# A change to a kernel

A Trainium2 kernel in raw Bass. Each change is traced through the code before it is run; then its result is given, and at the end why.

## The inputs

The reference program's inputs, by name, type and shape:

~~~text
x: float32 [8, 128, 128]
ctx_768: float32 [8, 77, 96]
L0_xattn_q_w: float32 [128, 128]
L0_xattn_q_b: float32 [128]
L0_xattn_kv_w: float32 [96, 256]
L0_xattn_kv_b: float32 [256]
L0_xattn_proj_w: float32 [128, 128]
L0_xattn_proj_b: float32 [128]
L0_ffn_norm_scale: float32 [128]
L0_ffn_wg: float32 [128, 16]
L0_ffn_bg: float32 [16]
L0_ffn_w1: float32 [16, 128, 256]
L0_ffn_b1: float32 [16, 256]
L0_ffn_w2: float32 [16, 128, 128]
L0_ffn_b2: float32 [16, 128]
L1_xattn_Wq: float32 [128, 1024]
L1_xattn_Wk: float32 [96, 1024]
L1_xattn_Wv: float32 [96, 1024]
L1_xattn_Wo: float32 [1024, 128]
L1_xattn_bo: float32 [128]
L1_ffn_Wr: float32 [128, 8]
L1_ffn_br: float32 [8]
L1_ffn_W1: float32 [8, 128, 512]
L1_ffn_b1: float32 [8, 512]
L1_ffn_W2: float32 [8, 512, 128]
L1_ffn_b2: float32 [8, 128]
~~~

## The kernel

This version passes the check below. Parts that the changes do not touch are left out, as marked.

~~~python
from contextlib import ExitStack
import numpy as np
import concourse.bass as bass
from concourse import mybir
ALU = mybir.AluOpType
ACT = mybir.ActivationFunctionType
F32 = mybir.dt.float32
I32 = mybir.dt.int32
U32 = mybir.dt.uint32
AX_X = mybir.AxisListType.X
B = 8
T = 128
D = 128
M = 77
DC = 96
NH = 16
HD = (8, 64)
VW = 32
NG = 4
GH = NH // NG
GM = GH * M
E = (16, 8)
TOPK = (4, 1)
REGION = 8
UNIT = (2, 1)
CAND = tuple(REGION // u for u in UNIT)
UNITS = tuple(B * TOPK[n] // UNIT[n] + E[n] for n in range(2))
EXTRA = UNITS[0] - E[0] - 1
LEAD = 8
ORDER = [("fixed", e) for e in range(LEAD)]
for _n in range(E[0] - LEAD):
    ORDER += [("extra", _n), ("fixed", LEAD + _n)]
ORDER += [("extra", _n) for _n in range(E[0] - LEAD, EXTRA)]
EXTRA_1 = B * T // 128 - 1
ORDER_1 = [("fixed", e) for e in range(E[1])] + [("extra", n) for n in range(EXTRA_1)]
NT = (EXTRA, EXTRA_1)
RES = ((0, 4), (4, 8), (8, 10), (10, 13), (13, 16))
FF = (128, 512)
WCOL = (2 * 128 + 128 + 2, 512 + 512 + 4 + 128)
EPS = 1e-5
WARM = (9, 8)
SLOT_WARM = 2
RAW = B - 2
BOTH = ((0, 7), (1, 0), (1, 6))
LOOP_WARM = (6, 6)
LIMIT = 7.0
ALPHA = 1.702
GATE_LIMIT = float(np.float32(LIMIT / (1.0 + np.exp(-ALPHA * LIMIT))))
RING = 4
NOWHERE = float(B * T)
LAG_H, LAG_HS, LAG_Y = (2, 1), 3, (4, 2)
META = 8
ROW = D + META
C_ID = 0
C_QB = C_ID + 128
C_KB = C_QB + 1
C_HEAD = C_KB + 2
C_NH = C_HEAD + 4
C_FIRST = C_NH + 1
C_LT = C_FIRST
C_ONE = C_LT + 128
C_IOTA = C_ONE + 128
C_RB = C_IOTA + 48
C_PL = C_RB + 16
C_PL_W = 3 + 16
C_RS = C_PL + 2 * C_PL_W
C_SUM = C_RS + 16
C_STD = C_SUM + 128
C_TOK = C_STD + 2
C_PAD = C_TOK + B
C_ALL = C_PAD + len(ORDER_1)
def shape_constants(q_b, kv_b):
    c = np.zeros((128, C_ALL), np.float32)
    c[:, C_QB] = q_b
    c[:, C_KB:C_KB + 2] = kv_b.reshape(2, 128).T
    p = np.arange(128)
    c[:, C_ID:C_ID + 128] = np.eye(128)
    c[:, C_LT:C_LT + 128] = p[:, None] < p[None, :]
    c[:, C_ONE:C_ONE + 128] = 1
    c[:, C_IOTA:C_IOTA + 48] = np.arange(48)
    c[:, C_HEAD:C_HEAD + 4] = (p[:, None] % 32) // 8 == np.arange(4)[None, :]
    c[0, C_RB:C_RB + 16] = np.arange(16) * REGION * 128
    for layer in range(2):
        o = C_PL + layer * C_PL_W
        e, t = p // CAND[layer], p % CAND[layer]
        c[:, o] = np.where(t == 0, 1e9, 128 * UNIT[layer] * t + REGION * 128 * e)
        c[:, o + 1] = REGION * e + UNIT[layer] * t - REGION * E[layer]
        c[:, o + 2] = e
        c[:, o + 3:o + 3 + E[layer]] = 128 * UNIT[layer] * (e[:, None] < np.arange(E[layer])[None, :])
    c[:, C_RS:C_RS + 16] = 256 * (np.arange(16) - 15)
    c[:, C_NH] = -0.5
    c[:, C_STD:C_STD + 2] = 0.5, -0.5
    c[:, C_PAD:C_PAD + len(ORDER_1)] = 128 * np.arange(len(ORDER_1)) + p[:, None]
    c[:, C_TOK:C_TOK + B] = 128 * np.arange(B) + p[:, None] - NOWHERE
    for j in range(GH):
        c[:, C_SUM + 40 * j:C_SUM + 40 * j + 8] = 1
    return c
def head_rows():
    c = np.zeros((128, GH, M), np.float32)
    for p in range(128):
        if p % 32 < GH:
            c[p, p % 32] = 1
    return c
FIRST = ((0, 1), (1, 4), (4, 8))
K0_BANK = ("T0", "T1", "T0")
XT0_BANK = ("S2", "M", "M")
Q0_BANK = ("S3", "O", "M")
KEYS_T = ("S2", "S3", "T0", "T1")
BANK = ({"xnT": "M", "u": "O", "logits": "M", "proj": "M", "rank": "M"},
        {"xnT": "O", "pv": "OM", "logits": "O", "proj": "M", "rank": "O"})
LAST = {("xnT", 0, 0): "T0", ("xnT", 1, 0): "T0", ("rank", 4, 0): "S0", ("xnT", 5, 0): "S1", ("logits", 5, 0): "S0", ("pv", 7, 1): "S2", ("proj", 7, 0): "S3",
        ("rank", 5, 0): "S0", ("xnT", 6, 0): "S1", ("logits", 6, 0): "M", ("xnT", 7, 0): "T0", ("rank", 6, 0): "S1",
        ("logits", 7, 0): "T1", ("rank", 7, 0): "S0"}
def bank_of(what, layer, b, n=0):
    if layer and (what, b, n) in LAST:
        return LAST[what, b, n]
    return BANK[layer]["pv"][n] if what == "pv" else BANK[layer][what]
def values_in(b):
    return (2 * b + 4, 2 * b + 5) if 0 < b < 4 else ()
def extras_at(p):
    return [m for m in range(EXTRA) if RING + (3 * m + 1) // 2 == p]
def plan_banks():
    job, count, next_key = {}, {}, [0]
    def use(bank, *what):
        count[bank] = count.get(bank, 0) + 1
        job[(bank, *what)] = count[bank]
    for n in range(3):
        use(K0_BANK[n], "k0", n)
    use("O", "v0", 0)
    use("M", "v0", 1)
    use("S2", "xT0", 0)
    use("S3", "q0", 0)
    use("M", "xT0", 1)
    use("M", "vbias")
    use("O", "q0", 1)
    use("M", "xT0", 2)
    def scores(layer, b):
        for g in range(NG):
            use(f"S{g}", "scores", layer, b, g)
    def maps(half, part=range(8)):
        for c in part:
            for k in range(2):
                use(map_bank(half, c, k), "map", half, c, k)
    def values(start, count):
        for n in range(start, start + count):
            use(v1_bank(n), "v1", n)
    def product(what, layer, b, n=0):
        use(bank_of(what, layer, b, n), what, layer, b, n)
    def transposed(layer, b, g):
        use(f"T{g % 2}", "pT", layer, b, g)
    def key_products(count):
        for n in range(next_key[0], next_key[0] + count):
            use(key_bank(n), "k1", n)
        next_key[0] += count
    def attention_0():
        for i in range(B):
            use("S0", "scores", 0, i, 0)
            use("S2", "scores", 0, i, 1)
            if i == 2:
                use("M", "q0", 2)
            if 0 <= i - 3 < B - 4:
                product("rank", 0, i - 3)
            if 0 <= i - 1:
                product("u", 0, i - 1)
            if 0 <= i - 2:
                product("xnT", 0, i - 2)
            use("S0", "nmT", i)
            if 0 <= i - 2:
                product("logits", 0, i - 2)
            for g in range(NG):
                use(KEYS_T[g], "keysT", i, g)
            if i >= B - 2:
                product("rank", 0, i - 2)
            if 0 <= i - 1:
                product("proj", 0, i - 1)
        key_products(2)
        product("xnT", 0, B - 2)
        use("T1", "sums", B - 1)
        product("u", 0, B - 1)
        product("logits", 0, B - 2)
        product("rank", 0, B - 2)
        product("proj", 0, B - 1)
        key_products(1)
        product("xnT", 0, B - 1)
        key_products(1)
        product("logits", 0, B - 1)
        key_products(2)
        product("rank", 0, B - 1)
# ... lines 189 to 238 left out
    def fill_in(n):
        key_products(1)
        values(n, 1)
# ... lines 242 to 255 left out
    def base(layer):
        for n in range(2):
            use(f"T{n}", "gT", layer, n)
        for n in range(2):
            use(f"T{n}", "b2", layer, n)
# ... lines 261 to 267 left out
    def units_1():
        for p in range(len(ORDER_1)):
            use(f"T{p % 2}", "x1", p)
            use(hbank(p, 0), "h1", p, 0)
            use(hbank(p, 1), "h1", p, 1)
            use(ybank(p), "y1", p)
# ... lines 274 to 280 left out
def hbank(p, half):
    return f"S{2 * (p % 2) + half}"
def ybank(p):
    return ("O", "M")[p % 2]
def v1_bank(n):
    if n >= 12:
        return ("T0", "T1", "S0", "S1")[n - 12]
    return ("T1", "O")[n % 2] if n >= 6 else ("O", "M")[n % 2]
def map_bank(half, c, k):
    if half and c >= 6:
        return (("O", "M"), ("T0", "T1"))[c - 6][k]
    return (("S0", "S1"), ("S2", "S3"), ("T0", "T1"))[(8 * half + c) % 3][k]
def key_bank(n):
    return ("S0", "S1", "S2", "S3", "T0", "T1")[n % 6]
def build(nc, x, ctxT, cst, ind, q_w, kv_w, proj_w, proj_b, norm_s, wg, bg, wp0, b2_0,
# ... lines 296 to 298 left out
    xs_dram = nc.dram_tensor("dispatched", [rows, ROW], F32, kind="Internal").ap()
    ys_dram = nc.dram_tensor("expert_out", [len(ORDER) * UNIT[0] * 128, D], F32, kind="Internal").ap()
    out_rows = out.rearrange("b t d -> (b t) d")
    with ExitStack() as ctx:
        def sb(name, shape, dt=F32):
            return ctx.enter_context(nc.sbuf_tensor(name, shape, dt))
        def sem(name):
            return ctx.enter_context(nc.semaphore(name))
        bank_S = ctx.enter_context(nc.psum_tensor("bank_S", [128, NG, 512], F32))
        bank = {f"S{g}": bank_S[:, g, :] for g in range(NG)}
        bank |= {n: ctx.enter_context(nc.psum_tensor(f"bank_{n}", [128, 512], F32)) for n in ("T0", "T1", "O", "M")}
        filled = {n: sem(f"filled_{n}") for n in bank}
        freed = {n: sem(f"freed_{n}") for n in bank}
        C = sb("C", [128, C_ALL])
        ident = C[:, C_ID:C_ID + 128]
        before = C[:, C_LT:C_LT + 128]
        ones = C[:, C_ONE:C_ONE + 128]
        X = sb("X", [128, B, D])
        XB = sb("XB", [128, B, D])
        XR = sb("XR", [128, B, D])
        rows_in = sb("rows_in", [128, B, ROW])
        XN = rows_in[:, :, 0:D]
        row_data = rows_in[:, :, D:ROW]
        X2 = sb("X2", [128, B, D])
        XA = sb("XA", [128, B, D])
        ctx_sb = sb("ctx_sb", [DC, B * M])
        qw_sb = sb("qw_sb", [128, 128])
        qb_sb = C[:, C_QB:C_QB + 1]
        kvb_sb = C[:, C_KB:C_KB + 2]
        kbm = sb("kbm", [128, GH])
        vb_bc = sb("vb_bc", [128, 128])
        pbv = sb("pbv", [128, 128])
        pw_sb = sb("pw_sb", [128, 128])
        pb_sb = sb("pb_sb", [128, 128])
        ns_sb = sb("ns_sb", [128, 128])
        wg_sb = sb("wg_sb", [128, 16])
        bg_sb = sb("bg_sb", [128, 16])
        b20_sb = sb("b20_sb", [16, 128])
        Wq_sb = sb("Wq_sb", [128, 8, 128])
        Wk_sb = sb("Wk_sb", [DC, 1024])
        Wv_sb = sb("Wv_sb", [DC, 1024])
        Wo_sb = sb("Wo_sb", [128, 8, 128])
        bo_sb = sb("bo_sb", [128, 128])
        Wr_sb = sb("Wr_sb", [128, 8])
        br_sb = sb("br_sb", [128, 8])
        wr_l, br_l = (wg_sb, Wr_sb), (bg_sb, br_sb)
        K1 = sb("K1", [128, 8, B * M])
        late = sb("late", [128, B * NH * HD[1]])
        V1 = late[0:M, :].rearrange("p (b h d) -> p b h d", b=B, h=NH)
        wd = late[:, 0:EXTRA * WCOL[0]].rearrange("p (u c) -> p u c", c=WCOL[0])
        wd1 = late[:, 0:EXTRA_1 * WCOL[1]].rearrange("p (u c) -> p u c", c=WCOL[1])
        W = sb("W", [128, B * NH * M])
        A1 = W[:].rearrange("p (b h m) -> p b h m", b=B, h=NH)
        o_q = GH * B * M
        o_i = o_q + B * T
        o_kv = o_i + GM
        o_v = E[1] * WCOL[1] - B * NH * VW
        KX0 = W[:, 0:o_q].rearrange("p (j m) -> p j m", j=GH)
        QT0 = W[:, o_q:o_i]
        ind_sb = W[:, o_i:o_kv]
        kvw_sb = W[0:DC, o_kv:o_kv + 256]
        V0 = W[0:M, o_v:o_v + B * NH * VW].rearrange("p (b h d) -> p b h d", b=B, h=NH)
        w0 = W[:, 0:E[0] * WCOL[0]].rearrange("p (u c) -> p u c", c=WCOL[0])
        w1 = W[:, 0:E[1] * WCOL[1]].rearrange("p (u c) -> p u c", c=WCOL[1])
        XT1 = sb("XT1", [128, 128])
        loop_in = sb("loop_in", [128, max(8 * ROW + 1024, len(ORDER_1) * ROW)])
        XT0 = loop_in[:, 0:B * T]
        scratch = sb("scratch", [128, 2 * NG * GM])
        P = scratch[:].rearrange("p (s g c) -> p s g c", s=2, g=NG)
        PT = sb("PT", [M, NG, GH * 128])
        negmax = sb("negmax", [128, NG, GH])
        PT0 = (PT[:], scratch[0:M, 0:NG * GH * 128].rearrange("p (g c) -> p g c", g=NG))
        NM = sb("NM", [128, 2, NG, 32])
        NMT = sb("NMT", [128, 128])
        recip = sb("recip", [128, NG, GH])
        psum = sb("psum", [128, 2, NG, GH])
        RS = sb("RS", [128, 128])
        OS = sb("OS", [128, 2, NH * 64])
        OT = sb("OT", [128, 8, 128])
        XNT = sb("XNT", [128, 128])
        zeros = sb("zeros", [128, ROW])
        warm = sb("warm", [128, 512], mybir.dt.bfloat16)
        st6 = sb("st6", [128, B, 6])
        mv = sb("mv", [128, B, 2])
        var_eps = sb("var_eps", [128, B, 2])
        rstd = sb("rstd", [128, B, 2])
        res_a = sb("res_a", [128, B])
        res_b = sb("res_b", [128, B])
        lg = sb("lg", [128, B, 16])
        top8 = sb("top8", [128, B, 8])
        idx8 = sb("idx8", [128, 8], U32)
        which = sb("which", [128, B, 4])
        rank_in = sb("rank_in", [128, B, 4])
        row_base = sb("row_base", [128, B, 4])
        vdif = sb("vdif", [128, B, 8])
        vexp = sb("vexp", [128, B, 8])
        vsum = sb("vsum", [128, B])
        vrec = sb("vrec", [128, B])
        gates = sb("gates", [128, B, 4])
        hot = sb("hot", [128, B, 4, 16])
        mask = sb("mask", [128, B, 16])
        mcum = sb("mcum", [128, B, 16])
        prod = sb("prod", [128, 2, 4, 16])
        slot_u = sb("slot_u", [128, B, 4], U32)
        gfp = sb("gfp", [128, B, 4, 16])
        gf = sb("gf", [128, B, 16])
        mexp = sb("mexp", [128, 64])
        act_c = sb("act_c", [128, 1])
        act_bc = sb("act_bc", [128, 128])
        pos_c = sb("pos_c", [128, 1])
        ohj = sb("ohj", [128, 48])
        table = sb("table", [1, 96], I32)
        pad_row = sb("pad_row", [128, len(ORDER_1)])
        token = sb("token", [128, len(ORDER_1)], U32)
        region_shift = sb("region_shift", [128, 16])
        red = sb("red", [128, B, 4])
        yslot = sb("yslot", [128, B, 4], U32)
        gfT = OT[0:16, :, :].rearrange("p c t -> p (c t)")
        G = sb("G", [128, 2, 4, 128])
        xin = loop_in[:, 0:8 * ROW].rearrange("p (u d) -> p u d", d=ROW)
        xeT = loop_in[:, 8 * ROW:8 * ROW + 1024].rearrange("p (u t) -> p u t", t=128)
        xin_1 = loop_in[:, 0:len(ORDER_1) * ROW].rearrange("p (u d) -> p u d", d=ROW)
        row_in = xin_1[:, :, D:ROW]
        xeT_1 = OT[:, 0:RING, :]
        ha, hb = (scratch[:, 512 * n:512 * n + 512].rearrange("p (u t) -> p u t", u=4) for n in range(2))
        hs = OS[:, 0, :].rearrange("p (u t) -> p u t", u=8)
        h1 = (ha, hb)
        y_sum = scratch[:, 1024:1280].rearrange("p (n d) -> p n d", n=2)
        rows_out = hs
        yo = OS[:, 1, :].rearrange("p (u t) -> p u t", u=8)
        act_in = sb("act_in", [128, 1])
        ld_x = [sem(f"ld_x{n}") for n in range(len(FIRST))]
        ld_cst = sem("ld_cst")
        ld_rest = sem("ld_rest")
        ld_a = sem("ld_a")
        ld_b = sem("ld_b")
        ld_k = sem("ld_k")
        ld_c = sem("ld_c")
        dve_step = sem("dve_step")
        pool_step = sem("pool_step")
        ones_v = sem("ones_v")
        zero_set = sem("zero_set")
        warm_ready = sem("warm_ready")
        zeroed = [sem(f"zeroed{n}") for n in range(REGION + 1)]
        xb_ready = sem("xb_ready")
        ln_stats = sem("ln_stats")
        ln_rstd = sem("ln_rstd")
        xa_ready = sem("xa_ready")
        max_ready = sem("max_ready")
        p_ready = sem("p_ready")
        nm_zeroed = sem("nm_zeroed")
        kbm_ready = sem("kbm_ready")
        vb_ready = sem("vb_ready")
        xnp_ready = sem("xnp_ready")
        res_ready = sem("res_ready")
        residual = sem("residual")
        rt_stats = sem("rt_stats")
        rt_rstd = sem("rt_rstd")
        xn_ready = sem("xn_ready")
        vdif_ready = sem("vdif_ready")
        vexp_ready = sem("vexp_ready")
        mask_ready = sem("mask_ready")
        cum_ready = sem("cum_ready")
        raw_ready = sem("raw_ready")
        slot_ready = sem("slot_ready")
        scattered = [sem(f"scattered{n}") for n in range(2)]
        gf_ready = sem("gf_ready")
        mexp_ready = sem("mexp_ready")
        act_ready = sem("act_ready")
        ohj_ready = sem("ohj_ready")
        yslot_ready = sem("yslot_ready")
        base_ready = sem("base_ready")
        gathered = [sem(f"gathered{n}") for n in range(2)]
        gathered_first = [sem(f"gathered_first{k}") for k in range(TOPK[0])]
        combined = sem("combined")
        x_in = [[sem(f"x_in{n}_{q}") for q in range((RING, len(ORDER_1))[n])] for n in range(2)]
        w_in = [[sem(f"w_in{n}_{q}") for q in range(NT[n])] for n in range(2)]
        w_res = [sem(f"w_res{g}") for g in range(len(RES))]
        w_res1 = [sem(f"w_res1_{e}") for e in range(E[1])]
        token_set = sem("token_set")
        words_zeroed = sem("words_zeroed")
        dif_ready = sem("dif_ready")
        exp_ready = sem("exp_ready")
        gate_set = sem("gate_set")
        xr_ready = sem("xr_ready")
        row_ready = sem("row_ready")
        row_out = [sem(f"row_out{q}") for q in range(8)]
        bias_res = sem("bias_res")
        bias_dyn = sem("bias_dyn")
        gate_ready = sem("gate_ready")
        gate_cut = sem("gate_cut")
        hb_ready = sem("hb_ready")
        hs_ready = sem("hs_ready")
        y_out = [sem(f"y_out{q}") for q in range(RING)]
        def J(b, *what):
            return job[(b, *what)]
        def product(what, layer, b, n=0):
            bk = bank_of(what, layer, b, n)
            return bk, J(bk, what, layer, b, n)
        def chosen(layer, b):
            return hot[:, b, 0, 0:E[1]] if layer else mask[:, b, :]
        def count_before(b, e):
            return mcum[:, b - 1, 0:e] if b else C[:, C_RB:C_RB + e]
        def tbank(q):
            return f"T{q % 2}"
        def weights_of(p):
            kind, n = ORDER[p]
            return w0[:, n, :] if kind == "fixed" else wd[:, n, :]
        def weights_1(p):
            kind, n = ORDER_1[p]
            return w1[:, n, :] if kind == "fixed" else wd1[:, n, :]
        def res_group(e):
            return [g for g, (lo, hi) in enumerate(RES) if lo <= e < hi][0]
        block = ctx.enter_context(nc.Block())
        @block.sync
        def _(sp):
            xv = x.rearrange("b t d -> t b d")
            sp.dma_start(X[:, 0:1, :], xv[:, 0:1, :]).then_inc(ld_x[0], 16)
            sp.dma_start(qw_sb[:], q_w).then_inc(ld_a, 16)
            for n in (1, 2):
                lo, hi = FIRST[n]
                sp.dma_start(X[:, lo:hi, :], xv[:, lo:hi, :]).then_inc(ld_x[n], 16)
            sp.dma_start(pb_sb[:], proj_b.partition_broadcast(128)).then_inc(ld_b, 16)
            sp.dma_start(pw_sb[:], proj_w).then_inc(ld_b, 16)
            sp.dma_start(ns_sb[:], norm_s.partition_broadcast(128)).then_inc(ld_b, 16)
            sp.dma_start(wg_sb[:], wg).then_inc(ld_b, 16)
            sp.dma_start(bg_sb[:], bg.partition_broadcast(128)).then_inc(ld_b, 16)
            sp.dma_start(b20_sb[:], b2_0).then_inc(ld_b, 16)
            sp.wait_ge(zero_set, 1)
            xz = xs_dram[0:REGION * E[0] * 128, :].rearrange("(e r p) d -> r p e d", r=REGION, p=128)
            for r in range(REGION):
                sp.dma_start(xz[r], zeros[:, None, :].to_broadcast([128, E[0], ROW])).then_inc(zeroed[r], 16)
            sp.dma_start(xs_dram[REGION * E[0] * 128:rows, :].rearrange("(u p) d -> p u d", p=128),
                         zeros[:, None, :].to_broadcast([128, 2, ROW])).then_inc(zeroed[REGION], 16)
            sp.dma_start(Wk_sb[:], Wk).then_inc(ld_k, 16)
            sp.dma_start(Wv_sb[:], Wv).then_inc(ld_c, 16)
            sp.dma_start(Wq_sb[:], Wq).then_inc(ld_c, 16)
            sp.dma_start(Wo_sb[:], Wo).then_inc(ld_c, 16)
            sp.dma_start(bo_sb[:], bo.partition_broadcast(128)).then_inc(ld_c, 16)
            sp.dma_start(Wr_sb[:], Wr).then_inc(ld_c, 16)
            sp.dma_start(br_sb[:], br.partition_broadcast(128)).then_inc(ld_c, 16)
            for bk in KEYS_T:
                sp.wait_ge(filled[bk], J(bk, "keysT", B - 1, KEYS_T.index(bk)))
            for g, (lo, hi) in enumerate(RES):
                if hi * WCOL[0] > o_v:
                    sp.wait_ge(filled["O"], J("O", "u", 0, B - 1, 0))
                sp.dma_start(w0[:, lo:hi, :], wp0[lo:hi, :, :].rearrange("e p n -> p e n")).then_inc(w_res[g], 16)
            def load_extra(n):
                ex = sp.value_load(table[0:1, EXTRA + n:EXTRA + n + 1], min_val=0, max_val=E[0] - 1)
                sp.dma_start(wd[:, n, :], wp0[bass.ds(ex, 1), :, :].rearrange("e p n -> p (e n)"))\
                    .then_inc(w_in[0][n], 16)
            sp.wait_ge(scattered[0], 16 * B * TOPK[0])
            for p, (kind, n) in enumerate(ORDER):
                if p == RING:
                    sp.wait_ge(freed["O"], J("O", "table", 0))
                    sp.wait_ge(zeroed[REGION], 16)
                for m in extras_at(p):
                    load_extra(m)
                if p >= RING:
                    sp.wait_ge(filled[tbank(p)], J(tbank(p), "x0", p - RING))
                if kind == "fixed":
                    row = n * REGION * 128
                else:
                    row = sp.snap(sp.value_load(table[0:1, n:n + 1], min_val=0, max_val=REGION * E[0]) * 128)
                r = 2 * (p % RING)
                sp.dma_start(xin[:, r:r + 2, :], xs_dram[bass.ds(row, 256), :].rearrange("(p u) d -> p u d", u=2))\
                    .then_inc(x_in[0][p % RING], 16)
            for u in (len(ORDER) - 2, len(ORDER) - 1):
                sp.wait_ge(filled[ybank(u)], J(ybank(u), "y0", u))
            for e in range(E[1]):
                sp.wait_ge(filled["S3"], J("S3", "scores", 1, e, 3))
                sp.dma_start(w1[:, e, :], wp1[e]).then_inc(w_res1[e], 16)
            sp.wait_ge(scattered[1], 16 * B * TOPK[1])
            for e in range(E[1]):
                row = REGION * 128 * e
                sp.dma_start(xin_1[:, e, :], xs_dram[row:row + 128, :]).then_inc(x_in[1][e], 16)
            sp.wait_ge(freed["O"], J("O", "table", 1))
            def load_extra_1(n):
                ex = sp.value_load(table[0:1, EXTRA_1 + n:EXTRA_1 + n + 1], min_val=0, max_val=E[1] - 1)
                sp.dma_start(wd1[:, n, :], wp1[bass.ds(ex, 1), :, :].rearrange("e p n -> p (e n)"))\
                    .then_inc(w_in[1][n], 16)
            for n in range(EXTRA_1):
                load_extra_1(n)
                row = sp.snap(sp.value_load(table[0:1, n:n + 1], min_val=0, max_val=REGION * E[1]) * 128)
                sp.dma_start(xin_1[:, E[1] + n, :], xs_dram[bass.ds(row, 128), :]).then_inc(x_in[1][E[1] + n], 16)
            for q in range(8):
                sp.wait_ge(row_out[q], 16 * len(range(q, len(ORDER_1), 8)))
            for q in range(RING):
                sp.wait_ge(y_out[q], 16 * len(range(q, len(ORDER), RING)))
        @block.gpsimd
        def _(pool):
            steps = [0]
            def link(ins):
                steps[0] += 1
                ins.then_inc(pool_step, 1)
                pool.wait_ge(pool_step, steps[0])
            nc.gpsimd.memset(zeros[:], 0.0).then_inc(zero_set, 1)
            nc.gpsimd.memset(V0[:, 0:5], 0.0).then_inc(ones_v, 1)
            def rsqrt_eps(dst, tmp, src, n):
                link(nc.gpsimd.tensor_scalar(tmp, src, EPS, None, ALU.add))
                return nc.gpsimd.tensor_tensor(dst, tmp, C[:, C_NH:C_NH + 1].to_broadcast([128, n]) if n > 1 else C[:, C_NH:C_NH + 1], ALU.pow)
            pool.wait_ge(ld_cst, 16)
            for n, (lo, hi) in enumerate(FIRST):
                pool.wait_ge(ln_stats, n + 1)
                rsqrt_eps(rstd[:, lo:hi, 0], var_eps[:, lo:hi, 0], mv[:, lo:hi, 1], hi - lo).then_inc(ln_rstd, 1)
            pool.wait_ge(freed["M"], J("M", "vbias"))
            for b in range(B):
                nc.gpsimd.tensor_tensor(XB[:, b, :], X[:, b, :], pbv[:], ALU.add).then_inc(xb_ready, 1)
            pool.wait_ge(ld_rest, 16)
            nc.gpsimd.memset(row_data, 0.0).then_inc(words_zeroed, 1)
            def route_rstd(layer, b):
                pool.wait_ge(rt_stats, layer * B + b + 1)
                if layer == 0:
                    nc.gpsimd.tensor_scalar(var_eps[:, b, 0:1], mv[:, b, 1:2], EPS, None, ALU.add)
                    link(nc.gpsimd.tensor_scalar(var_eps[:, b, 1:2], mv[:, b, 1:2], 1.0 + EPS, EPS * EPS,
                                                 ALU.mult, ALU.add))
                    nc.gpsimd.tensor_tensor(rstd[:, b, :], var_eps[:, b, :],
                                            C[:, C_NH:C_NH + 1].to_broadcast([128, 2]), ALU.pow).then_inc(rt_rstd, 1)
                else:
                    link(nc.gpsimd.tensor_scalar(var_eps[:, b, 0:1], row_data[:, b, 1:2], EPS, None, ALU.add))
                    nc.gpsimd.tensor_tensor(row_data[:, b, 2:4], var_eps[:, b, 0:1].to_broadcast([128, 2]),
                                            C[:, C_STD:C_STD + 2], ALU.pow).then_inc(rt_rstd, 1)
            def scatter(layer, b, which=None):
                pool.wait_ge(slot_ready, layer * B + b + 1)
                pool.wait_ge(xn_ready, layer * B + b + 1)
                if layer == 0:
                    pool.wait_ge(zeroed[b], 16)
                    if b == 0:
                        pool.wait_ge(words_zeroed, 1)
                else:
                    pool.wait_ge(gate_set, b + 1)
                for k in which or range(TOPK[layer]):
                    nc.gpsimd.indirect_dma_start(
                        out=xs_dram, out_offset=bass.IndirectOffsetOnAxis(ap=slot_u[:, b, k:k + 1], axis=0),
                        in_=rows_in[:, b, :], in_offset=None).then_inc(scattered[layer], 16)
            def gather(b, which=None):
                if b >= 2:
                    pool.wait_ge(combined, b - 1)
                for k in which or range(TOPK[0]):
                    nc.gpsimd.indirect_dma_start(
                        out=G[:, b % 2, k, :], out_offset=None, in_=ys_dram,
                        in_offset=bass.IndirectOffsetOnAxis(ap=yslot[:, b, k:k + 1], axis=0))\
                        .then_inc(gathered[b % 2] if b else gathered_first[k], 16)
            def ln_pow(b):
                pool.wait_ge(ln_stats, len(FIRST) + b + 1)
                rsqrt_eps(rstd[:, b, 0:1], var_eps[:, b, 0:1], mv[:, b, 1:2], 1).then_inc(ln_rstd, 1)
            for b in range(B - 3):
                route_rstd(0, b)
                if b:
                    scatter(0, b - 1)
            scatter(0, B - 4, range(2))
            route_rstd(0, B - 3)
            scatter(0, B - 4, range(2, 4))
            scatter(0, B - 3, range(2))
            route_rstd(0, B - 2)
            scatter(0, B - 3, range(2, 4))
            scatter(0, B - 2, range(1))
            route_rstd(0, B - 1)
            scatter(0, B - 2, range(1, 4))
            scatter(0, B - 1)
            def fixed_units():
                for g, (lo, hi) in enumerate(RES):
                    pool.wait_ge(w_res[g], 16)
                    nc.gpsimd.tensor_tensor(w0[:, lo:hi, 385], w0[:, lo:hi, 385], ones[:, 0:hi - lo], ALU.add)\
                        .then_inc(bias_res, 1)
                for p in range(len(ORDER) + 2):
                    if 0 <= p - 2 < len(ORDER) and ORDER[p - 2][0] == "extra":
                        n = ORDER[p - 2][1]
                        pool.wait_ge(w_in[0][n], 16)
                        bias = wd[:, n, 385:386]
                        nc.gpsimd.tensor_tensor(bias, bias, ones[:, 0:1], ALU.add).then_inc(bias_dyn, 1)
            fixed_units()
            pool.wait_ge(scattered[0], 16 * B * TOPK[0])
            nc.gpsimd.drain()
            nc.gpsimd.tensor_copy(row_data[:, :, 5], C[:, C_TOK:C_TOK + B]).then_inc(token_set, 1)
            pool.wait_ge(yslot_ready, 1)
            for q in range(RING):
                pool.wait_ge(y_out[q], 16 * len(range(q, len(ORDER), RING)))
            gather(0)
            gather(1, (0, 1))
            ln_pow(0)
            gather(1, (2, 3))
            gather(2, (0, 1, 2))
            ln_pow(1)
            gather(2, (3,))
            for b in range(B):
                if b + 3 < B:
                    gather(b + 3, (0, 1))
                if b + 2 < B:
                    ln_pow(b + 2)
                if b + 3 < B:
                    gather(b + 3, (2, 3))
                if 0 <= b - 1:
                    route_rstd(1, b - 1)
                if 0 <= b - 3:
                    scatter(1, b - 3)
            route_rstd(1, B - 1)
            scatter(1, B - 3)
            scatter(1, B - 2)
            scatter(1, B - 1)
            nc.gpsimd.drain()
            for u in range(len(ORDER_1)):
                pool.wait_ge(row_ready, u + 1)
                nc.gpsimd.indirect_dma_start(
                    out=out_rows, out_offset=bass.IndirectOffsetOnAxis(ap=token[:, u:u + 1], axis=0),
                    in_=rows_out[:, u % 8, :], in_offset=None, bounds_check=B * T - 1, oob_is_err=False)\
                    .then_inc(row_out[u % 8], 16)
        @block.scalar
        def _(act):
            act.dma_start(C[:, 0:C_FIRST], cst[:, 0:C_FIRST]).then_inc(ld_cst, 16)
            act.dma_start(ctx_sb[:], ctxT).then_inc(ld_a, 16)
            act.dma_start(kvw_sb[:], kv_w).then_inc(ld_a, 16)
            act.dma_start(ind_sb[:], ind).then_inc(ld_b, 16)
            act.dma_start(C[:, C_FIRST:C_ALL], cst[:, C_FIRST:C_ALL]).then_inc(ld_rest, 16)
            act.wait_ge(zero_set, 1)
            nc.scalar.activation(act_in[:], zeros[:, 0:1], ACT.Exp)
            def copy_out(bk, n, dst, src, func=ACT.Copy, **kw):
                act.wait_ge(filled[bk], n)
                nc.scalar.activation(dst, src, func, **kw).then_inc(freed[bk], 1)
            act.wait_ge(ld_cst, 16)
            def keys_out(n):
                bk, (lo, hi) = K0_BANK[n], FIRST[n]
                act.wait_ge(filled[bk], J(bk, "k0", n))
                act.wait_ge(kbm_ready, 1)
                for j in range(GH):
                    ins = nc.scalar.activation(KX0[:, j, M * lo:M * hi], bank[bk][:, 0:M * (hi - lo)],
                                               ACT.Identity, bias=kbm[:, j:j + 1],
                                               scale=C[:, C_HEAD + j:C_HEAD + j + 1])
                ins.then_inc(freed[bk], 1)
            def values_out(n):
                bk = ("O", "M")[n]
                act.wait_ge(ones_v, 2)
                act.wait_ge(filled[bk], J(bk, "v0", n))
                v = bank[bk][0:M, :].rearrange("p (b g j d) -> p b g j d", b=4, g=NG, j=GH)
                vx = V0[:, 4 * n:4 * n + 4, :, :].rearrange("p b (g j) c -> p b g j c", j=GH)
                for j in range(GH):
                    ins = nc.scalar.activation(vx[:, :, :, j, 8 * j:8 * j + 8], v[:, :, :, j, :], ACT.Copy)
                ins.then_inc(freed[bk], 1)
            def exps_0(b, g):
                if b >= 2:
                    act.wait_ge(filled["O"], J("O", "u", 0, b - 2, 0))
                copy_out(KEYS_T[g], J(KEYS_T[g], "keysT", b, g), PT0[b % 2][:, g, :], bank[KEYS_T[g]][0:M, :],
                         ACT.Exp, scale=float(HD[0]) ** -0.5)
            def nm_out(b):
                if b > 0:
                    act.wait_ge(filled["T1"], J("T1", "keysT", b - 1, NG - 1))
                act.wait_ge(filled["S0"], J("S0", "nmT", b))
                nc.scalar.activation(NMT[:], bank["S0"][:, 384:512], ACT.Copy).then_inc(freed["S0"], 1)
            def xn_scaled(b):
                act.wait_ge(xnp_ready, b + 1)
                act.wait_ge(rt_rstd, b + 1)
                nc.scalar.activation(XN[:, b, :], XA[:, b, :], ACT.Copy, scale=rstd[:, b, 1:2]).then_inc(xn_ready, 1)
            def exps(b, g, heads=range(GH)):
                act.wait_ge(max_ready, 2 * b + g // 2 + 1)
                tb = f"T{g % 2}"
                if b >= 2:
                    act.wait_ge(filled[tb], J(tb, "pT", 1, b - 2, g))
                else:
                    act.wait_ge(filled["O"], J("O", "u", 0, B - 1, 0))
                for j in heads:
                    ins = nc.scalar.activation(P[:, b % 2, g, M * j:M * j + M], bank[f"S{g}"][:, M * j:M * j + M], ACT.Exp,
                                               bias=negmax[:, g, j:j + 1], accum_out=psum[:, b % 2, g, j:j + 1])
                if heads[-1] == GH - 1:
                    ins.then_inc(freed[f"S{g}"], 1)
            def pT_out(layer, b, g):
                if layer and b > 0:
                    bk, n = product("pv", 1, b - 1, g // 2)
                    act.wait_ge(filled[bk], n)
                else:
                    act.wait_ge(filled["O"], J("O", "u", 0, B - 1, 0))
                bk = f"T{g % 2}"
                copy_out(bk, J(bk, "pT", layer, b, g), PT[:, g, :], bank[bk][0:M, :])
            def xT_out(b):
                if b > 0:
                    act.wait_ge(filled["S3"], J("S3", "scores", 1, b - 1, 3))
                copy_out("T0", J("T0", "xT", b), XT1[:], bank["T0"][:, 0:128])
            def map_out(half, part):
                for c in part:
                    for k in range(1 + ((half, c) in BOTH)):
                        bk = map_bank(half, c, k)
                        copy_out(bk, J(bk, "map", half, c, k), A1[:, 4 * half:4 * half + 4, 2 * c + k, :],
                                 bank[bk][:, 0:308].rearrange("p (b m) -> p b m", b=4))
            def v1_out(n):
                bk, b, half = v1_bank(n), n // 2, n % 2
                copy_out(bk, J(bk, "v1", n), V1[:, b, 8 * half:8 * half + 8, :],
                         bank[bk][0:M, :].rearrange("p (h d) -> p h d", h=8))
            def oT_out(layer, b, n):
                bk, use = product("pv", layer, b, n)
                if b > 0 or layer:
                    pk, done = product("proj", layer, b - 1) if b else product("proj", 0, B - 1)
                    act.wait_ge(filled[pk], done)
                copy_out(bk, use, OT[:, 4 * n:4 * n + 4, :], bank[bk][:].rearrange("p (c t) -> p c t", c=4))
            def xnT_out(layer, b):
                bk, use = product("xnT", layer, b)
                if b > 0 or layer:
                    lk, done = product("logits", layer, b - 1) if b else product("logits", 0, B - 1)
                    act.wait_ge(filled[lk], done)
                copy_out(bk, use, XNT[:], bank[bk][:, 0:128])
            def gate_exps():
                act.wait_ge(vdif_ready, 1)
                nc.scalar.activation(vexp[:, :, 0:4], vdif[:, :, 0:4], ACT.Exp).then_inc(vexp_ready, 1)
            def gate_exp(b):
                act.wait_ge(dif_ready, b + 1)
                nc.scalar.activation(vexp[:, b, :], vdif[:, b, :], ACT.Exp).then_inc(exp_ready, 1)
            def k1_out(start, count):
                for n in range(start, start + count):
                    bk, c, half = key_bank(n), n // 2, n % 2
                    copy_out(bk, J(bk, "k1", n), K1[:, c, 308 * half:308 * half + 308], bank[bk][:, 0:308],
                             scale=float(HD[1]) ** -0.5)
            def attention_0():
                for i in range(B):
                    if i == 2:
                        copy_out("M", J("M", "q0", 2), QT0[:, 512:1024], bank["M"][:], ACT.Identity, bias=qb_sb)
                    if 0 <= i - 2:
                        xnT_out(0, i - 2)
                    nm_out(i)
                    if 0 <= i - 2:
                        xn_scaled(i - 2)
# ... lines 817 to 887 left out
            def gT_out(n):
                bk = f"T{n}"
                copy_out(bk, J(bk, "gT", 0, n), gfT[0:E[0], 512 * n:512 * n + 512], bank[bk][0:E[0], :])
# ... lines 891 to 904 left out
            def fixed_units():
                for p in range(len(ORDER) + LAG_Y[0]):
                    if p < len(ORDER):
                        if p >= RING:
                            for half in range(2):
                                hbk = hbank(p - RING, half)
                                act.wait_ge(filled[hbk], J(hbk, "h0", p - RING, half))
                        r = 2 * (p % RING)
                        copy_out(tbank(p), J(tbank(p), "x0", p), xeT[:, r:r + 2, :],
                                 bank[tbank(p)][:, 0:256].rearrange("p (u t) -> p u t", u=2))
                    if 0 <= p - LAG_H[0] < len(ORDER):
                        u = p - LAG_H[0]
                        hbk, s2 = hbank(u, 0), slice(2 * (u % 2), 2 * (u % 2) + 2)
                        if u >= 2:
                            act.wait_ge(hs_ready, u - 1)
                        act.wait_ge(filled[hbk], J(hbk, "h0", u, 0))
                        nc.scalar.activation(ha[:, s2, :], bank[hbk][:, 0:256].rearrange("p (u t) -> p u t", u=2),
                                             ACT.Gelu_apprx_sigmoid, bias=weights_of(u)[:, 384:385])\
                            .then_inc(freed[hbk], 1)
                    if 0 <= p - LAG_Y[0]:
                        u = p - LAG_Y[0]
                        if u >= RING:
                            act.wait_ge(y_out[u % RING], 16 * (u // RING))
                        r = 2 * (u % RING)
                        copy_out(ybank(u), J(ybank(u), "y0", u), yo[:, r:r + 2, :],
                                 bank[ybank(u)][:, 0:256].rearrange("p (u t) -> p u t", u=2))
                        kind, n = ORDER[u]
                        row = 256 * (n if kind == "fixed" else E[0] + n)
                        act.wait_ge(freed[ybank(u)], J(ybank(u), "y0", u))
                        act.dma_start(ys_dram[row:row + 256, :].rearrange("(p u) d -> p u d", u=2),
                                      yo[:, r:r + 2, :]).then_inc(y_out[u % RING], 16)
                        if p - len(ORDER) in (0, 1):
                            gT_out(p - len(ORDER))
                    if 6 <= p < 6 + B:
                        b = p - 6
                        if b == 0:
                            act.wait_ge(res_ready, 1)
                        nc.scalar.activation(XR[:, b, :], XR[:, b, :], ACT.Identity, bias=res_b[:, b:b + 1],
                                             scale=res_a[:, b:b + 1]).then_inc(residual, 1)
# ... lines 944 to 972 left out
        def _(dve):
            steps = [0]
            def link(ins):
                steps[0] += 1
                ins.then_inc(dve_step, 1)
                dve.wait_ge(dve_step, steps[0])
            def stats(src, b, dst=mv):
                link(nc.vector.bn_stats(st6[:, b, :], src))
                return nc.vector.bn_aggr(dst[:, b, 0:2], st6[:, b, :])
# ... lines 982 to 990 left out
            def xT0_out(n):
                bk, (lo, hi) = XT0_BANK[n], FIRST[n]
                dve.wait_ge(filled[bk], J(bk, "xT0", n))
                nc.vector.tensor_copy(XT0[:, T * lo:T * hi], bank[bk][:, 0:T * (hi - lo)]).then_inc(freed[bk], 1)
            def q0_out(n):
                bk, (lo, hi) = Q0_BANK[n], FIRST[n]
                dve.wait_ge(filled[bk], J(bk, "q0", n))
                nc.vector.tensor_scalar(QT0[:, T * lo:T * hi], bank[bk][:, 0:T * (hi - lo)], qb_sb, None, ALU.add)\
                    .then_inc(freed[bk], 1)
            def first_norm(b):
                nc.vector.tensor_scalar(XA[:, b, :], X[:, b, :], mv[:, b, 0:1], rstd[:, b, 0:1],
                                        ALU.subtract, ALU.mult).then_inc(xa_ready, 1)
# ... lines 1003 to 1012 left out
            def bias_out():
                dve.wait_ge(ld_b, LD_B)
                n = J("M", "vbias")
                dve.wait_ge(filled["M"], n)
                nc.vector.tensor_tensor(pbv[:], bank["M"][:, 0:128], pb_sb[:], ALU.add).then_inc(freed["M"], 1)
# ... lines 1018 to 1041 left out
            def map_out(half, part):
                for c in part:
                    bk = map_bank(half, c, 1)
                    dve.wait_ge(filled[bk], J(bk, "map", half, c, 1))
                    nc.vector.tensor_copy(A1[:, 4 * half:4 * half + 4, 2 * c + 1, :],
                                          bank[bk][:, 0:308].rearrange("p (b m) -> p b m", b=4)).then_inc(freed[bk], 1)
            def v1_out(n):
                bk, b, half = v1_bank(n), n // 2, n % 2
                dve.wait_ge(filled[bk], J(bk, "v1", n))
                nc.vector.tensor_copy(V1[:, b, 8 * half:8 * half + 8, :],
                                      bank[bk][0:M, :].rearrange("p (h d) -> p h d", h=8)).then_inc(freed[bk], 1)
            def last_sums():
                dve.wait_ge(filled["T1"], J("T1", "sums", B - 1))
                nc.vector.reciprocal(RS[:], bank["T1"][:, 0:128]).then_inc(freed["T1"], 1)
# ... lines 1056 to 1075 left out
            def normed(layer, b):
                dve.wait_ge(rt_rstd, layer * B + b + 1)
                nc.vector.tensor_scalar(XN[:, b, :], XR[:, b, :], row_data[:, b, 0:1], row_data[:, b, 3:4],
                                        ALU.subtract, ALU.mult).then_inc(xn_ready, 1)
            def raw_rows(b):
                dve.wait_ge(rt_stats, B + b + 1)
                nc.vector.tensor_scalar(XA[:, b, :], XR[:, b, :], row_data[:, b, 0:1], None, ALU.subtract)\
                    .then_inc(raw_ready, 1)
            def centred(b):
                dve.wait_ge(rt_stats, b + 1)
                nc.vector.scalar_tensor_tensor(XA[:, b, :], XR[:, b, :], mv[:, b, 0:1], ns_sb[:],
                                               ALU.subtract, ALU.mult).then_inc(xnp_ready, 1)
            def logits_out(layer, b):
                e = E[layer]
                bk, n = product("logits", layer, b)
                dve.wait_ge(filled[bk], n)
                if layer and b < RAW:
                    ins = nc.vector.tensor_tensor(lg[:, b, 0:e], bank[bk][:, 0:e], br_l[layer][:, 0:e], ALU.add)
                else:
# ... lines 1095 to 1099 left out
            def choose(layer, b):
                top_indices(layer, b)
                top_mask(layer, b)
            def top_indices(layer, b):
                e, k = E[layer], TOPK[layer]
                bk, n = product("logits", layer, b)
                if layer:
# ... lines 1107 to 1110 left out
            def top_mask(layer, b):
                e, k = E[layer], TOPK[layer]
                ins = nc.vector.tensor_tensor(hot[:, b, 0:k, 0:e],
                                              C[:, None, C_IOTA:C_IOTA + e].to_broadcast([128, k, e]),
# ... lines 1115 to 1130 left out
            def place(layer, b):
                e, k = E[layer], TOPK[layer]
                bk, n = product("rank", layer, b)
                dve.wait_ge(filled[bk], n)
# ... lines 1135 to 1145 left out
            def combine(b, part=None):
                k = TOPK[0]
                if b:
                    dve.wait_ge(gathered[b % 2], 16 * k * (b // 2 + b % 2))
                for j in part or range(k):
# ... lines 1151 to 1154 left out
                    if j < k - 1:
                        link(ins)
                if part and k - 1 not in part:
                    return
                ins.then_inc(combined, 1)
# ... lines 1160 to 1163 left out
            def attn_norm(b):
                dve.wait_ge(ln_rstd, len(FIRST) + b + 1)
                nc.vector.tensor_scalar(XA[:, b, :], X2[:, b, :], mv[:, b, 0:1], rstd[:, b, 0:1],
                                        ALU.subtract, ALU.mult).then_inc(xa_ready, 1)
# ... lines 1168 to 1304 left out
            def result_slots():
                rs = C_RS
                e, bk = E[0], B * TOPK[0]
                dve.wait_ge(filled["M"], J("M", "start", 0))
                nc.vector.tensor_tensor(region_shift[:, 0:e], bank["M"][:, 0:e], C[:, rs:rs + e], ALU.subtract)\
# ... lines 1310 to 1336 left out
            def fixed_units():
                for p in range(LAG_H[0], len(ORDER) + LAG_HS):
                    if 0 <= p - LAG_HS:
                        u = p - LAG_HS
                        s2, r = slice(2 * (u % 2), 2 * (u % 2) + 2), 2 * (u % RING)
                        dve.wait_ge(freed[hbank(u, 0)], J(hbank(u, 0), "h0", u, 0))
                        nc.vector.tensor_scalar(ha[:, s2, :], ha[:, s2, :], GATE_LIMIT, None, ALU.min)\
                            .then_inc(gate_cut, 1)
                        dve.wait_ge(gate_cut, u + 1)
                        nc.vector.scalar_tensor_tensor(hs[:, r:r + 2, :], hb[:, s2, :], 1.0 - LIMIT, ha[:, s2, :],
                                                       ALU.max, ALU.mult).then_inc(hs_ready, 1)
                    if p - LAG_H[0] < len(ORDER):
                        u = p - LAG_H[0]
                        kind, n = ORDER[u]
                        s2, hbk = slice(2 * (u % 2), 2 * (u % 2) + 2), hbank(u, 1)
                        if kind == "fixed":
                            dve.wait_ge(bias_res, res_group(n) + 1)
                        else:
                            dve.wait_ge(bias_dyn, n + 1)
                        if u >= 2:
                            dve.wait_ge(hs_ready, u - 1)
                        dve.wait_ge(filled[hbk], J(hbk, "h0", u, 1))
                        nc.vector.tensor_scalar(hb[:, s2, :], bank[hbk][:, 0:256].rearrange("p (u t) -> p u t", u=2),
                                                weights_of(u)[:, 385:386], LIMIT + 1.0, ALU.add, ALU.min)\
                            .then_inc(freed[hbk], 1)
# ... lines 1362 to 1413 left out
        def _(pe):
            def use(bk, n):
                if n > 1:
                    pe.wait_ge(freed[bk], n - 1)
                return bank[bk]
            def keep_clock(o, n=1):
                for _ in range(n):
                    nc.tensor.matmul(o[:], warm[:, 0:128], warm[:], start=True, stop=True)
            pe.wait_ge(warm_ready, 1)
            keep_clock(bank["T0"], WARM[0])
            def k0(n):
                bk, (lo, hi) = K0_BANK[n], FIRST[n]
                o = use(bk, J(bk, "k0", n))
                nc.tensor.matmul(o[:, 0:M * (hi - lo)], kvw_sb[:, 0:128], ctx_sb[:, M * lo:M * hi],
                                 start=True, stop=True).then_inc(filled[bk], 1)
# ... lines 1429 to 1452 left out
            def vbias():
                o = use("M", J("M", "vbias"))
                pe.wait_ge(ld_b, LD_B)
                pe.wait_ge(vb_ready, 1)
                nc.tensor.matmul(o[:, 0:128], vb_bc[:], pw_sb[:], start=True, stop=True).then_inc(filled["M"], 1)
# ... lines 1458 to 1471 left out
            def shiftT(b):
                o = use("S0", J("S0", "nmT", b))
                pe.wait_ge(freed["S2"], J("S2", "scores", 0, b, 1))
                nc.tensor.transpose(o[:, 384:512], NM[:, b % 2, :, :], ident).then_inc(filled["S0"], 1)
# ... lines 1476 to 1537 left out
            def scores(b, n):
                if n == 0:
                    pe.wait_ge(freed["T0"], J("T0", "xT", b))
                if b % 4 == 0 and n == 0:
                    for c in (4, 5, 6, 7):
                        for k in range(2):
# ... lines 1544 to 1583 left out
            def xnT(layer, b):
# ... lines 1585 to 1590 left out
                else:
                    pe.wait_ge(xn_ready, B + b + 1)
                rows = XN if layer and b < RAW else XA
                nc.tensor.transpose(o[:, 0:128], rows[:, b, :], ident).then_inc(filled[bk], 1)
            def logits(layer, b):
# ... lines 1596 to 1611 left out
            def xT(b):
                o = use("T0", J("T0", "xT", b))
                pe.wait_ge(xa_ready, B + b + 1)
                nc.tensor.transpose(o[:, 0:128], XA[:, b, :], ident).then_inc(filled["T0"], 1)
# ... lines 1616 to 1798 left out
            def fixed_units():
                for p in range(len(ORDER) + LAG_Y[0]):
                    if p < len(ORDER):
                        o = use(tbank(p), J(tbank(p), "x0", p))
                        if p == 0:
                            keep_clock(o, LOOP_WARM[0])
                        pe.wait_ge(x_in[0][p % RING], 16 * (p // RING + 1))
                        for u in range(2):
                            ins = nc.tensor.transpose(o[:, 128 * u:128 * u + 128], xin[:, 2 * (p % RING) + u, 0:D], ident)
                        ins.then_inc(filled[tbank(p)], 1)
                    if 0 <= p - LAG_H[0] < len(ORDER):
                        u = p - LAG_H[0]
                        kind, n = ORDER[u]
                        pe.wait_ge(freed[tbank(u)], J(tbank(u), "x0", u))
                        if kind == "fixed":
                            pe.wait_ge(w_res[res_group(n)], 16)
                        else:
                            pe.wait_ge(w_in[0][n], 16)
                        r = 2 * (u % RING)
                        for half in range(2):
                            hbk = hbank(u, half)
                            o = use(hbk, J(hbk, "h0", u, half))
                            nc.tensor.matmul(o[:, 0:256], weights_of(u)[:, 128 * half:128 * half + 128], xeT[:, r:r + 2, :],
                                             start=True, stop=True).then_inc(filled[hbk], 1)
                    if 0 <= p - LAG_Y[0]:
                        u = p - LAG_Y[0]
                        o = use(ybank(u), J(ybank(u), "y0", u))
                        if p >= len(ORDER):
                            base_part(p - len(ORDER))
                        pe.wait_ge(hs_ready, u + 1)
                        for m in range(2):
                            ins = nc.tensor.matmul(o[:, 128 * m:128 * m + 128], hs[:, 2 * (u % RING) + m, :],
                                                   weights_of(u)[:, 256:384], start=True, stop=True)
                        ins.then_inc(filled[ybank(u)], 1)
# ... lines 1833 to 1870 left out
LD_A = 16 * 3
LD_B = 16 * 7
LD_C = 16 * 6
def kernel(x, ctx_768, L0_xattn_q_w, L0_xattn_q_b, L0_xattn_kv_w, L0_xattn_kv_b, L0_xattn_proj_w, L0_xattn_proj_b,
# ... lines 1875 to 1879 left out
    def a(v):
        return np.asarray(v)
# ... lines 1882 to 1911 left out
    aps = {k: nc.dram_tensor(f"{k}_dram", v.shape, mybir.dt.from_np(v.dtype), kind="ExternalInput").ap()
           for k, v in arrays.items()}
    out = nc.dram_tensor("out_dram", (B, T, D), F32, kind="ExternalOutput").ap()
# ... lines 1915 to 1918 left out
~~~

## The check

Each version is built for the chip and then run in the instruction-level simulator with its race detector on. The run must end, and the outputs must be finite and agree with the reference within bounds. A version can fail by a data race, a semaphore race, a deadlock, NaN or inf, wrong values, a read of memory that it has not written, or a refusal by the build. The simulator fills memory that was never written with NaN and refuses most reads of bytes that still belong to an earlier tile.

## Change 1, to the kernel above

~~~diff
--- before.py
+++ after.py
@@ -40,6 +40,7 @@
 EPS = 1e-5
 WARM = (9, 8)
 SLOT_WARM = 2
+PACE = 2
 RAW = B - 2
 BOTH = ((0, 7), (1, 0), (1, 6))
 LOOP_WARM = (6, 6)
@@ -628,6 +629,9 @@
                 else:
                     pool.wait_ge(gate_set, b + 1)
                 for k in which or range(TOPK[layer]):
+                    landed = b * TOPK[0] + k + 1 - PACE
+                    if layer == 0 and b < B - 3 and landed > 0:
+                        pool.wait_ge(scattered[0], 16 * landed)
                     nc.gpsimd.indirect_dma_start(
                         out=xs_dram, out_offset=bass.IndirectOffsetOnAxis(ap=slot_u[:, b, k:k + 1], axis=0),
                         in_=rows_in[:, b, :], in_offset=None).then_inc(scattered[layer], 16)
~~~

### Trace

1. The diff, hunk by hunk.
   - Hunk 1 adds the host constant `PACE = 2`. It touches no buffer, bank or semaphore.
   - Hunk 2 is inside `scatter` on the gpsimd queue. Before each layer 0 indirect DMA with `b < B - 3`, it computes `landed = b * TOPK[0] + k + 1 - PACE` and, if positive, waits for `scattered[0]` to reach `16 * landed`. Shapes, indices and DMA operands are unchanged.

2. Name check for hunk 1. `PACE` is a module-level integer, read when the program is built. `b`, `k`, `TOPK` and `B` are in scope in `scatter`. `TOPK[0]` is 4 and `B` is 8, so the condition covers b = 0 to 4. No operand is added, so no engine rule and no memory space is involved.

3. Who increments `scattered[0]`? Only `.then_inc(scattered[layer], 16)` with layer 0, once per DMA. Number the DMAs i = 4b + k. The calls run b = 0, 1, 2, 3 whole, then `scatter(0, B - 4, range(2))` and `range(2, 4)` for b = 4. Those are preceded by `scatter(0, b - 1)` for loop b = 1 to 4, covering b = 0 to 3. The order is therefore i = 0, 1, 2, and so on to 19, with no gap. Then b = 5, 6, 7 follow without the new wait.

4. Can the count be unreachable? Ahead of DMA i, exactly i DMAs have been issued, worth at most 16·i. The wait asks for 16·(i − 1).
   - i = 0: landed = −1, no wait. i = 1: landed = 0, no wait.
   - i = 2: wait 16, with 32 to come.
   - i = 10 (b = 2, k = 2): wait 144, with 160 to come.
   - i = 19 (b = 4, k = 3): wait 288, with 304 to come.

   Issued DMAs finish without help from later Pool instructions, so each wait ends and no cycle forms. The `range(2, 4)` call has k = 2 and 3, so its numbering is right too.

5. Does one fixed set of increments meet each wait? At i = 2, DMAs 0 and 1 have both been issued. Between them there is only the k loop: for i = 1 `landed` is 0, so nothing waits for DMA 0. The wait for 16 can be met by DMA 0 alone, by DMA 1 alone, or by a mixture of their per-engine increments.

6. Does queue order close that? Both DMAs come from gpsimd, on the same software path. The Trainium skill's page on DMA bandwidth and descriptors says two DMAs through one engine and queue are not ordered in completion, and nothing orders the 16 engines. It gives exactly this arithmetic: with two DMAs in flight on one semaphore, a wait for the earlier one's count can pass on the later one's increments. So issue order does not close it.

7. Does some other wait drain the semaphore in between? At i = 3 the wait is 32 with 48 possible. The preceding wait established only 16, so DMAs 0, 1 and 2 may all still be partly open. At i = 4 (b = 1, k = 0) the intervening waits are `rt_stats`, the `pool_step` link, `slot_ready`, `xn_ready` and `zeroed[1]`. None of them waits for `scattered[0]`. The wait is 48, with DMAs 0 to 3 worth 64. At i = 19, 288 out of 304 is again below the issued total. Every new wait, 18 in all for i = 2 to 19, sits 16 short of what is outstanding.

8. Do the older waits on this semaphore share the trouble? `sp.wait_ge(scattered[0], 16 * B * TOPK[0])` and the same line on gpsimd ask for 512, the sum of all 32 DMAs. Only all of them together can meet that. Likewise `gathered_first[k]` has one semaphore per k, and `x_in`, `y_out` and `row_out` are split per ring slot. The new wait is of another kind: a partial total.

9. Is any data exposed? The scatter reads `rows_in` and `slot_u` and writes distinct rows of `xs_dram`. Nothing reads those bytes on the strength of the new wait. The readers in `sync` and the `row_data` overwrite for column 5 stand behind the full 512. Delay on Pool postpones `route_rstd`, whose consumers wait on `rt_rstd`. No data race or wrong value follows, and `landed` has no other use.

10. `attention_0` and `place`, which feed `slot_ready`, are partly left out. They cannot add a wait on the gpsimd queue between DMAs 0 and 1, whose issuing loop is printed in full.

11. Weighing. The deadlock, data and operand questions close. What remains is the wait for 16 ahead of the third scatter, which either of two unordered DMAs can satisfy, repeated up to i = 19. It is present on every schedule and a race detector meets it first at i = 2. The forecast is a semaphore race, harmless to the numbers but reportable. The residual doubt is whether the detector treats software-queue DMAs as finishing in order.

Verdict before the run: it fails with a semaphore race (chance of passing: 9 in 100).

### Result

The version failed with a semaphore race.

~~~text
SemaphoreRace: Pool (I-885) waits for semaphore $160 scattered0 >= 16, which can be met by Pool (I-879) (incremented it to 16) and also by Pool (I-882) (incremented it to 32): on hardware the wait may pass after either.
~~~

## Trying a fix

Steps 5 and 7 found it: I-879 and I-882 are DMAs 0 and 1, and I-885, the wait for 16 on `scattered[0]`, stands ahead of DMA 2. A repair must wait only for issued totals; pairing keeps two DMAs in flight without another semaphore.

~~~diff
--- before.py
+++ after.py
@@ -630,6 +630,6 @@
                     pool.wait_ge(gate_set, b + 1)
                 for k in which or range(TOPK[layer]):
-                    landed = b * TOPK[0] + k + 1 - PACE
-                    if layer == 0 and b < B - 3 and landed > 0:
+                    landed = b * TOPK[0] + k
+                    if layer == 0 and b < B - 3 and k % PACE == 0 and landed > 0:
                         pool.wait_ge(scattered[0], 16 * landed)
                     nc.gpsimd.indirect_dma_start(
~~~

Waits now precede only DMAs 2, 4, up to 18, and ask for 32, 64, up to 288: exactly 16 per DMA issued so far. Only all of them together meet such a count, and later increments are ordered after the wait. At most two paced DMAs are open, since `TOPK[0]` is a multiple of `PACE`. No semaphore is added, and issued DMAs need no later Pool work, so a deadlock is unlikely. The remaining risk is a second fault hidden behind the first. Chance of passing: 94 in 100.

The patched version passed the check.

The run confirms that the build, the race detector and the output bounds accept waits on full issued totals; the patched version was not run on a chip. The patch cures the fault but orders more than the change asked. An even-numbered scatter from 2 to 18 now waits for both scatters of the pair before it, so the overlap across each pair boundary is given up. The limit of two paced scatters stays.

## Why change 1 failed

The deciding rule comes from the Trainium skill's DMA page, as step 6 says: scatters that share a semaphore may complete in either order, so a partial total does not tell which has landed. For equal increments like these, one that a wait did not count is safe only if ordered after that wait or after the increments that it counted. Before the change, the printed waits on `scattered[0]` asked only for 512, the whole total.

On a chip the wait could pass early, but by the printed lines no access relies on it: the `xs_dram` reads and the `row_data` overwrite stand behind the full 512. Only the pacing would slip; this was not run on a chip.

The trace in hindsight. Step 5 decided it, with step 6 supplying the completion rule; both hold. The recount agrees with the trace: waits of 16 at i = 2, 144 at i = 10 and 288 at i = 19, against 32, 160 and 304 already issued, and 18 waits in all.

The remark in step 9 that the scatter "writes distinct rows of `xs_dram`" rests on `place`, which is partly left out.

The result settles the doubt of step 11: the checker does not treat software-queue DMAs as finishing in order. The check found no second fault in the patched version.

To carry over. When a throttle wait is added to a stream of DMAs that share a semaphore, compare the awaited value with 16 times the number already issued; if it is smaller, DMAs that the wait does not count can meet it, unless they are ordered after the DMAs that it counts. Wait for all that has been issued on that semaphore, or use one semaphore per in-flight slot where the window has to slide.
